# A change to a kernel

A Trainium2 kernel in raw Bass. Each change is traced through the code before it is run; then its result is given, and at the end why.

## The inputs

The reference program's inputs, by name, type and shape:

~~~text
x: float32 [4, 256, 128]
ctx_1024: float32 [4, 1601, 128]
L0_attn_w_attn: float32 [384, 128]
L0_attn_b_attn: float32 [384]
L0_attn_w_proj: float32 [128, 128]
L0_attn_b_proj: float32 [128]
L0_xattn_Wq: float32 [128, 128]
L0_xattn_bq: float32 [128]
L0_xattn_Wk: float32 [128, 128]
L0_xattn_bk: float32 [128]
L0_xattn_Wv: float32 [128, 128]
L0_xattn_bv: float32 [128]
L0_xattn_Wo: float32 [128, 128]
L0_xattn_bo: float32 [128]
L0_ffn_router_w: float32 [128, 8]
L0_ffn_router_b: float32 [8]
L0_ffn_routed_w1: float32 [8, 128, 64]
L0_ffn_routed_w3: float32 [8, 128, 64]
L0_ffn_routed_w2: float32 [8, 64, 128]
L0_ffn_shared_w1: float32 [2, 128, 64]
L0_ffn_shared_w3: float32 [2, 128, 64]
L0_ffn_shared_w2: float32 [2, 64, 128]
~~~

## The kernel

This version passes the check below. Parts that the changes do not touch are left out, as marked.

~~~python
from contextlib import ExitStack
import numpy as np
import concourse.bass as bass
from concourse import mybir
F32 = mybir.dt.float32
BF16 = mybir.dt.bfloat16
ALU = mybir.AluOpType
ACT = mybir.ActivationFunctionType
AX = mybir.AxisListType
B, T, C, S = 4, 256, 128, 1601
H = 16
D = C // H
P = 128
NT = T // P
NC = -(-S // P)
LAST = S - (NC - 1) * P
G = 4
HG = H // G
NP = H // 2
E_RT, E_SH, HID = 8, 2, 64
NB = (E_RT + E_SH) * HID // P
NB_RT = E_RT * HID // P
KEEP = 50
ROUNDS = 7
DUMMY = ROUNDS * 8 - KEEP
TOP = 2
GDUMMY = 8 - TOP
SCALE = float(1.0 / np.sqrt(np.float32(D)))
EPS = 1e-5
BIG = 1.0e30
TAKEN = -3.0e38
TAKEN_BELOW = -2.0e38
PARTS = 6
HEAD_ROWS = PARTS * D
QK_ROWS = 2 * HEAD_ROWS
VH = D + 1
VROW = H * VH
ALL_ROWS = QK_ROWS + 2
W_QKV, W_PROJ, W_XQ, W_XK, W_XV, W_XO = 0, 3 * C, 4 * C, 5 * C, 6 * C, 7 * C
W_R = 8 * C
W_1 = W_R + E_RT
W_3 = W_1 + NB * P
W_2 = W_3 + NB * P
W_ALL = W_2 + NB * P
B_Q, B_XQ, B_K, B_XK = range(4)
R_V, R_PROJ, R_XV, R_XO, R_R = 0, C, 2 * C, 3 * C, 4 * C
R_ALL = 4 * C + E_RT
PIECES = [(0, 401), (401, 400), (801, 400), (1201, 400)]
KBANKS = [(0, 512), (512, 512), (1024, 512), (1536, S - 1536)]
VGROUPS = [range(0, 4), range(4, 8), range(8, 12), range(12, 13)]
class Stage:
    def __init__(self, sem, per):
        self.sem, self.per = sem, per
    def now(self, b, n=None):
        return b * self.per + (self.per if n is None else n)
    def last(self, b, n=None):
        return (b - 1) * self.per + (self.per if n is None else n)
def wait_past(eng, sem, value):
    if value > 0:
        eng.wait_ge(sem, value)
class Slots:
    def __init__(self, filled, emptied, jobs, unsignalled=()):
        self.n = len(filled)
        self.jobs = jobs
        self.index = {job: i for i, job in enumerate(jobs)}
        self.filled_sems, self.emptied_sems = filled, emptied
        assert len(self.index) == len(jobs)
        self.fills, count = {}, [0] * self.n
        for i, (step, b) in enumerate(jobs):
            count[i % self.n] += step[0] not in unsignalled
            self.fills[step, b] = count[i % self.n]
    def at(self, job, b):
        return self.index[job, b] % self.n
    def use(self, job, b):
        return self.index[job, b] // self.n + 1
    def filled(self, job, b):
        return self.filled_sems[self.at(job, b)]
    def emptied(self, job, b):
        return self.emptied_sems[self.at(job, b)]
    def wait_filled(self, eng, job, b):
        eng.wait_ge(self.filled(job, b), self.fills[job, b])
    def wait_emptied(self, eng, job, b):
        eng.wait_ge(self.emptied(job, b), self.use(job, b))
    def wait_free(self, eng, job, b):
        wait_past(eng, self.emptied(job, b), self.use(job, b) - 1)
def build(nc, x, ctxT, w_all, col_bias, row_bias, out):
    with ExitStack() as ctx:
        def sb(name, shape, dt=F32):
            return ctx.enter_context(nc.sbuf_tensor(name, shape, dt))
        def ps(name, shape):
            return ctx.enter_context(nc.psum_tensor(name, shape, F32))
        def sem(name):
            return ctx.enter_context(nc.semaphore(name))
        w = sb("w", [P, W_ALL])
        colb = sb("colb", [P, 4])
        colbs = sb("colbs", [P, 2])
        rowb = sb("rowb", [P, R_ALL])
        ident = sb("ident", [P, P])
        neg_before = sb("neg_before", [P, P])
        neg_ones = sb("neg_ones", [P, P])
        earlier = sb("earlier", [P, NT, T])
        acausal = sb("acausal", [P, NT, T])
        off_diag = sb("off_diag", [P, NT, T])
        minus_half = sb("minus_half", [P, NT, 1])
        expert_rows = sb("expert_rows", [E_RT, NB_RT, P])
        xin = sb("xin", [P, NT, C])
        xb = sb("xb", [P, NT, C])
        ctx_sb = sb("ctx_sb", [P, S])
        stats = sb("stats", [P, 3, NT, 6])
        mv = sb("mv", [P, 3, NT, 2])
        rstd = sb("rstd", [P, 3, NT, 1])
        var_eps = sb("var_eps", [P, 3, NT, 1])
        xn = sb("xn", [P, 3, NT, C])
        xnT = sb("xnT", [P, 3, T])
        qk = [sb("qk", [P, 2, T]), sb("q2", [P, 1, T])]
        qk_part = [sb("qk_part", [P, 3, 2, T], BF16), sb("q2_part", [P, 3, 1, T], BF16)]
        Qs = sb("Qs", [P, NP, 2, T], BF16)
        Ks = sb("Ks", [P, NP, T], BF16)
        Vs = sb("Vs", [P, NT * VROW + 32 - VH])
        S0 = sb("S0", [P, NT, T])
        nff = sb("nff", [P, NT, T + DUMMY])
        top = sb("top", [P, 2, NT, T + DUMMY])
        top8 = sb("top8", [P, NT, 8])
        bias = sb("bias", [P, NT, T])
        biasT = sb("biasT", [P, 3 * P])
        junk = sb("junk", [P, 2, NT, T])
        ones = junk[:].bitcast(BF16).rearrange("p i t n -> p (i t n)")[0:2, 0:S]
        smax = sb("smax", [P, NT, H])
        sm_neg = sb("sm_neg", [H, T])
        sm_part = sb("sm_part", [H, 2, T], BF16)
        biased = sb("biased", [P, 2, HG * T])
        probs = sb("probs", [P, 4, HG * T])
        yT = {k: sb(k + "yT", [P, G, T]) for k in "sx"}
        rden = {k: sb(k + "rden", [P, NT, H]) for k in "sx"}
        yrow = {k: sb(k + "yrow", [P, NT, C]) for k in "sx"}
        ycT = {k: sb(k + "ycT", [P, T]) for k in "sx"}
        x1 = sb("x1", [P, NT, C])
        x1b = sb("x1b", [P, 2, NT, C])
        kf = sb("kf", [P, S])
        k_part = sb("k_part", [P, 3, S], BF16)
        Kx = sb("Kx", [P, NP, S], BF16)
        Qx = [sb(f"Qx{i}", [P, NP, 2, T], BF16) for i in range(2)]
        Vx = sb("Vx", [P, 2, NC * VROW + 32 - VH])
        xmax4 = sb("xmax4", [P, 2, NT, HG, 4])
        xmax = sb("xmax", [P, 2, NT, HG])
        xm_neg = sb("xm_neg", [HG, T])
        xm_part = sb("xm_part", [HG, 2, 2, T], BF16)
        x2 = sb("x2", [P, NT, C])
        logits = sb("logits", [P, NT, E_RT + GDUMMY])
        ranked = sb("ranked", [P, NT, E_RT + GDUMMY])
        best8 = sb("best8", [P, NT, 8])
        neg_best = sb("neg_best", [P, NT, 1])
        eg = sb("eg", [P, NT, E_RT])
        egm = sb("egm", [P, NT, E_RT])
        gates = sb("gates", [P, NT, E_RT])
        gsum = sb("gsum", [P, NT, 1])
        grec = sb("grec", [P, NT, 1])
        gatesT = sb("gatesT", [E_RT, T])
        en = sb("en", [P, 2, T])
        sg = sb("sg", [P, 2, T])
        h13 = sb("h13", [P, 2, 2, T])
        hT = sb("hT", [P, NB, T])
        xout = sb("xout", [P, NT, C])
        scr_q = nc.dram_tensor("scr_q", (H, D, 6, T), BF16, kind="Internal").ap()
        scr_q2 = nc.dram_tensor("scr_q2", (H, D, 6, T), BF16, kind="Internal").ap()
        scr_k = nc.dram_tensor("scr_k", (H, D, 6, T), BF16, kind="Internal").ap()
        scr_xk = [nc.dram_tensor(f"scr_xk{b}", (H, D, 6, S), BF16, kind="Internal").ap() for b in range(B)]
        p_sc = [ps(f"p_sc{i}", [P, 2, 512]) for i in range(2)]
        p_pv = ps("p_pv", [P, 512])
        p_r = [ps(f"p_r{i}", [P, 512]) for i in range(3)]
        N = G * NC
        prep = [(0, "load"), (1, ("stats", 0)), (2, ("norm", 0)), (3, "xn1T"), (5, "qk"), (15, "v"), (20, "xb")]
        prep += [(6 + i, ("split", 0, i)) for i in range(4)] + [(6 + n, ("k", n)) for n in range(4)]
        prep += [(10, "qk_write"), (12, "qk_read")] + [(10 + 3 * i, ("k_split", i)) for i in range(4)]
        prep += [(14, "score0"), (15, "ff")] + [(16 + r, ("top", r)) for r in range(ROUNDS)]
        prep += [(23, "drop"), (24, "bias"), (25, "biasT")]
        prep += [(26 + h // 2, ("smax", h)) for h in range(H)] + [(34, "smT"), (35, "sm_split"), (36, "sm_send")]
        prep += [(41 + 2 * g, ("ssum", g)) for g in range(G)]
        prep += [(38 + i, ("sscore", i)) for i in range(G * NT)] + [(39 + i, ("sexp", i)) for i in range(G * NT)]
        prep += [(22, "k_write")]
        prep += [(49 + t, ("sy", t)) for t in range(NT)] + [(51, "sycT"), (52, "sproj"), (53, ("stats", 1)),
                                                            (54, ("norm", 1)), (55, "xn2T"), (56, "q2")]
        prep += [(57 + i, ("split", 1, i)) for i in range(4)] + [(61, "q2_write"), (62, "q2_read")]
        tail = [(3 + t, ("xy", t)) for t in range(NT)] + [(5, "xycT"), (6, "xproj"), (7, ("stats", 2)),
                                                          (8, ("norm", 2)), (9, "xn3T"), (11, "router"), (12, "gate1"),
                                                          (13, "gate2"), (14, "gate3"), (15, "gatesT")]
        tail += [(16 + 2 * n, ("h13", n)) for n in range(NB)] + [(17 + 2 * n, ("en1", n)) for n in range(NB)]
        tail += [(18 + 2 * n, ("h", n)) for n in range(NB)] + [(19 + 2 * n, ("gate", n)) for n in range(NB_RT)]
        tail += [(28, "ffn"), (29, "store")]
        pieces = [("xmax", g, t, j, n) for g in range(G) for t in range(NT) for j in range(HG)
                  for n in range(len(PIECES))]
        PG = len(pieces) // G
        LEAD, TURN = PG + 10, 3
        FIRST = -(-LEAD * N // len(pieces)) + 64
        EARLY = 12
        events = []
        for b in range(B):
            t0 = N * b
            start = t0 - FIRST - (EARLY if b else 0)
            events += [(start + t, 1, step, b) for t, step in prep]
            events += [(start + (11 if b < 2 else 48) + n, 1, ("vx", n), b) for n in range(len(VGROUPS))]
            for g in range(G):
                t = t0 - N + NC * (g + 1) + 1 if b else start + 30
                events.append((t, 1, ("kx_read", g), b))
                events.append((t0 + NC * (g + 1) + 1, 1, ("keep", g), b))
            for i in range(N):
                g, c = divmod(i, NC)
                events.append((t0 + i, 0, ("score", g, c), b))
                events.append((t0 + i + 1, 3, ("sum", g, c), b))
            for m, piece in enumerate(pieces):
                at = lambda m: t0 + (m - LEAD) * N / len(pieces)
                events.append((int(at(m) // 1), 2, piece, b))
                if (m + 1) % PG == 0:
                    g = piece[1]
                    events.append((int(at(m) // 1), 2, ("xmax8", g), b))
                    events.append((int(at(m + TURN) // 1), 2.5, ("xmT", g), b))
            events += [(t0 + N + t, 1, step, b) for t, step in tail]
        events.sort(key=lambda e: (e[0], e[1]))
        order = [(step, b) for _, _, step, b in events]
        in_ring = {"xn1T", "xn2T", "xn3T", "qk", "v", "k", "vx", "score0", "ff", "biasT", "smax", "smT", "ssum", "sy",
                   "sycT", "sproj", "q2", "xmax", "xmT", "xy", "xycT", "xproj", "router", "gatesT", "h13", "gate", "ffn"}
        def kind(step):
            return step if isinstance(step, str) else step[0]
        ring_jobs = [(step, b) for step, b in order if kind(step) in in_ring]
        score_jobs = [(step, b) for step, b in order if kind(step) in ("sscore", "score")]
        exp_jobs = [(step, b) for step, b in order if kind(step) in ("sexp", "score")]
        stages = []
        def stage(name, per):
            stages.append(Stage(sem(name), per))
            return stages[-1]
        def slots(name, n, jobs, unsignalled=()):
            return Slots([sem(f"{name}_filled{i}") for i in range(n)], [sem(f"{name}_emptied{i}") for i in range(n)], jobs,
                         unsignalled)
        ring = slots("ring", 3, ring_jobs, unsignalled=("ssum",))
        sc = slots("scores", 2, score_jobs)
        pr = slots("probs", 4, exp_jobs)
        scores_added = stage("scores_added", G * NT)
        def wait_scores_taken(eng, job, b):
            i = sc.index[job, b] - sc.n
            if i >= 0:
                before, bb = score_jobs[i]
                if before[0] == "sscore":
                    eng.wait_ge(scores_added.sem, scores_added.now(bb, before[1] + 1))
                else:
                    pr.wait_filled(eng, before, bb)
        sums_kept = stage("sums_kept", G)
        w_in, rows_set, const_step, consts, colbs_ready, ones_set, ones_in = sem("w_in"), sem("rows_set"), sem("const_step"), sem("consts"), sem("colbs_ready"), sem("ones_set"), sem("ones_in")
        x_in, ctx_in = stage("x_in", 16), stage("ctx_in", 16)
        ln_step = [stage(f"ln{k}_step", 4) for k in range(3)]
        xn_ready = [stage(f"xn{k}_ready", 2) for k in range(3)]
        var_ready = [stage(f"var{k}_ready", 1) for k in range(3)]
        rstd_ready = [stage(f"rstd{k}_ready", 1) for k in range(3)]
        part_step = [stage("qk_part_step", 3), stage("q2_part_step", 3)]
        part_ready = [stage("qk_part_ready", 1), stage("q2_part_ready", 1)]
        sqk_written, sqk_packed = stage("sqk_written", 96), stage("sqk_packed", 48)
        q2_written, q2_packed = stage("q2_written", 48), stage("q2_packed", 32)
        top_step = stage("top_step", 4 * ROUNDS)
        drop_ready, bias_ready = stage("drop_ready", 1), stage("bias_ready", 1)
        smax_first = stage("smax_first", H)
        sm_step, sm_ready, sm_packed = stage("sm_step", 1), stage("sm_ready", 1), stage("sm_packed", 32)
        rden_ready = {k: stage(k + "rden_ready", NT) for k in "sx"}
        xb_ready, x1b_ready = stage("xb_ready", 1), stage("x1b_ready", 1)
        kpart_step, kpart_ready = stage("kpart_step", 3), stage("kpart_ready", 1)
        xk_written = stage("xk_written", 48)
        xk_packed = [stage(f"xk_packed{g}", 16) for g in range(G)]
        xmax_ready = stage("xmax_ready", G)
        xm_step, xm_ready = stage("xm_step", G), stage("xm_ready", G)
        xm_packed = [stage(f"xm_packed{g}", 32) for g in range(G)]
        gate_step, eg_ready, gates_ready = stage("gate_step", 8), stage("eg_ready", 2), stage("gates_ready", 1)
        en_ready, en1_ready = stage("en_ready", NB), stage("en1_ready", NB)
        h_step, h_ready = stage("h_step", 2 * NB), stage("h_ready", NB)
        stored = stage("stored", 16)
        block = ctx.enter_context(nc.Block())
        @block.sync
        def _(sp):
            sp.dma_start(w[:], w_all).then_inc(w_in, 16)
            sp.dma_start(colb[:], col_bias).then_inc(w_in, 16)
            sp.dma_start(rowb[:], row_bias.to_broadcast([P, R_ALL])).then_inc(w_in, 16)
            sp.wait_ge(ones_set, 1)
            for keys, n in ((Ks, T), (Kx, S)):
                sp.dma_start(keys[QK_ROWS:ALL_ROWS], ones[0:2, 0:n].unsqueeze(1).to_broadcast([2, NP, n])).then_inc(ones_in, 16)
            sp.wait_ge(rows_set, 1)
            def to_scratch(scratch, src, repeat, done):
                dst = scratch.rearrange("h d c n -> (h d) c n")
                n = src.shape[-1]
                for k, (c0, width) in enumerate(((0, 3), (3, 2), (5, 1))):
                    part = src[:, k:k + 1, :].to_broadcast([P, width, n]) if repeat else src[:, 0:width, :]
                    sp.dma_start(dst[:, c0:c0 + width, :], part).then_inc(done.sem, 16)
            def keys_from_scratch(dst, scratch, p0, p1, done):
                src = scratch.rearrange("(p s) d c n -> (s d c) p n", s=2)
                sp.dma_start(dst[0:QK_ROWS, p0:p1, :], src[:, p0:p1, :]).then_inc(done.sem, 16)
            def queries_from_scratch(dst, scratch, done):
                src = scratch.rearrange("(p s) d c n -> s (d c) p n", s=2)
                for s in range(2):
                    sp.dma_start(dst[s * HEAD_ROWS:(s + 1) * HEAD_ROWS, :, s, :], src[s]).then_inc(done.sem, 16)
            def max_rows(dst, part, p0, p1, done):
                for r in range(2):
                    row = dst[QK_ROWS + r:QK_ROWS + r + 1, p0:p1].rearrange("o p s n -> o (p s) n")
                    sp.dma_start(row, part[:, r, :]).then_inc(done.sem, 16)
            for step, b in order:
                if step == "load":
                    wait_past(sp, xn_ready[0].sem, xn_ready[0].last(b))
                    wait_past(sp, xb_ready.sem, xb_ready.last(b))
                    sp.dma_start(xin[:], x[b].rearrange("(t p) c -> p t c", p=P)).then_inc(x_in.sem, 16)
                    if b:
                        ring.wait_filled(sp, ("vx", 3), b - 1)
                    sp.dma_start(ctx_sb[:], ctxT[b]).then_inc(ctx_in.sem, 16)
                elif step == "qk_write":
                    sp.wait_ge(part_ready[0].sem, part_ready[0].now(b))
                    to_scratch(scr_q, qk_part[0][:, :, 0, :], True, sqk_written)
                    to_scratch(scr_k, qk_part[0][:, :, 1, :], False, sqk_written)
                elif step == "qk_read":
                    sp.wait_ge(sqk_written.sem, sqk_written.now(b))
                    queries_from_scratch(Qs, scr_q, sqk_packed)
                    keys_from_scratch(Ks, scr_k, 0, NP, sqk_packed)
                elif step == "k_write":
                    sp.wait_ge(kpart_ready.sem, kpart_ready.now(b))
                    to_scratch(scr_xk[b], k_part[:], False, xk_written)
                elif step[0] == "kx_read":
                    g = step[1]
                    sp.wait_ge(xk_written.sem, xk_written.now(b))
                    if b:
                        sc.wait_filled(sp, ("score", g, NC - 1), b - 1)
                    keys_from_scratch(Kx, scr_xk[b], 2 * g, 2 * g + 2, xk_packed[g])
                elif step == "sm_send":
                    sp.wait_ge(sm_ready.sem, sm_ready.now(b))
                    max_rows(Qs, sm_part, 0, NP, sm_packed)
                elif step == "q2_write":
                    sp.wait_ge(part_ready[1].sem, part_ready[1].now(b))
                    to_scratch(scr_q2, qk_part[1][:, :, 0, :], True, q2_written)
                elif step == "q2_read":
                    sp.wait_ge(q2_written.sem, q2_written.now(b))
                    sp.wait_ge(rows_set, 3)
                    if b > 1:
                        sc.wait_filled(sp, ("score", G - 1, NC - 1), b - 2)
                    queries_from_scratch(Qx[b % 2], scr_q2, q2_packed)
                elif step[0] == "xmT":
                    g = step[1]
                    sp.wait_ge(xm_ready.sem, xm_ready.now(b, g + 1))
                    max_rows(Qx[b % 2], xm_part[:, g % 2], 2 * g, 2 * g + 2, xm_packed[g])
                elif step == "store":
                    ring.wait_emptied(sp, "ffn", b)
                    sp.dma_start(out[b].rearrange("(t p) c -> p t c", p=P), xout[:]).then_inc(stored.sem, 16)
            sp.wait_ge(stored.sem, stored.now(B - 1))
        @block.gpsimd
        def _(pool):
            count = [0]
            def step(ins):
                count[0] += 1
                ins.then_inc(const_step, 1)
                pool.wait_ge(const_step, count[0])
            nc.gpsimd.memset(ident[:], 0.0)
            nc.gpsimd.memset(neg_before[:], -1.0)
            nc.gpsimd.memset(neg_ones[:], -1.0)
            nc.gpsimd.memset(earlier[:], 1.0)
            nc.gpsimd.memset(acausal[:], 0.0)
            nc.gpsimd.memset(off_diag[:], -BIG)
            nc.gpsimd.memset(expert_rows[:], 1.0)
            nc.gpsimd.memset(Vs[:], 0.0)
            nc.gpsimd.memset(minus_half[:], -0.5)
            nc.gpsimd.memset(nff[:, :, T:], 1.0)
            nc.gpsimd.memset(logits[:, :, E_RT:], 3.0e38)
            step(nc.gpsimd.memset(Vx[:], 0.0))
            nc.gpsimd.memset(Vs[:, 0:NT * VROW].rearrange("p (h d) -> p h d", d=VH)[:, :, D:VH], 1.0)
            for i in range(2):
                nc.gpsimd.memset(Vx[:, i, 0:NC * VROW].rearrange("p (h d) -> p h d", d=VH)[:, :, D:VH], 1.0)
            nc.gpsimd.affine_select(out=ident[:], in_=ident[:], compare_op=ALU.not_equal, fill=1.0, base=0,
                                    pattern=[[-1, P]], channel_multiplier=1)
            nc.gpsimd.affine_select(out=neg_before[:], in_=neg_before[:], compare_op=ALU.is_gt, fill=0.0, base=0,
                                    pattern=[[1, P]], channel_multiplier=-1)
            nc.gpsimd.affine_select(out=acausal[:], in_=acausal[:], compare_op=ALU.is_ge, fill=-BIG, base=0,
                                    pattern=[[P, NT], [-1, T]], channel_multiplier=1)
            nc.gpsimd.affine_select(out=off_diag[:], in_=off_diag[:], compare_op=ALU.not_equal, fill=0.0, base=0,
                                    pattern=[[P, NT], [-1, T]], channel_multiplier=1)
            step(nc.gpsimd.affine_select(out=earlier[:], in_=earlier[:], compare_op=ALU.is_gt, fill=0.0, base=0,
                                         pattern=[[P, NT], [-1, T]], channel_multiplier=1))
            nc.gpsimd.memset(earlier[:, :, 0:1], 0.0)
            step(nc.gpsimd.affine_select(out=expert_rows[:], in_=expert_rows[:], compare_op=ALU.is_ge, fill=0.0,
                                         base=0, pattern=[[P, NB_RT], [1, P]], channel_multiplier=-HID))
            nc.gpsimd.affine_select(out=expert_rows[:], in_=expert_rows[:], compare_op=ALU.is_ge, fill=0.0,
                                    base=HID - 1, pattern=[[-P, NB_RT], [-1, P]],
                                    channel_multiplier=HID).then_inc(consts, 1)
            pool.wait_ge(w_in, 48)
            def row(r0):
                return rowb[:, r0:r0 + C].unsqueeze(1).to_broadcast([P, NT, C])
            for step, b in order:
                if step[0] == "stats":
                    k = step[1]
                    pool.wait_ge(ln_step[k].sem, ln_step[k].now(b))
                    nc.gpsimd.tensor_scalar(var_eps[:, k], mv[:, k, :, 1:2], EPS, None, ALU.add).then_inc(var_ready[k].sem, 1)
                    pool.wait_ge(var_ready[k].sem, var_ready[k].now(b))
                    nc.gpsimd.tensor_tensor(rstd[:, k], var_eps[:, k], minus_half[:], ALU.pow).then_inc(rstd_ready[k].sem, 1)
                elif step == "xb":
                    pool.wait_ge(x_in.sem, x_in.now(b))
                    if b:
                        ring.wait_emptied(pool, "sproj", b - 1)
                    nc.gpsimd.tensor_tensor(xb[:], xin[:], row(R_PROJ), ALU.add).then_inc(xb_ready.sem, 1)
                elif step[0] == "k_split":
                    i = step[1]
                    if i == 0:
                        for n in range(1, 4):
                            ring.wait_emptied(pool, ("k", n), b)
                        wait_past(pool, xk_written.sem, xk_written.last(b))
                        nc.gpsimd.tensor_copy(k_part[:, 0, :], kf[:]).then_inc(kpart_step.sem, 1)
                        continue
                    pool.wait_ge(kpart_step.sem, kpart_step.now(b, i))
                    if i == 1:
                        nc.gpsimd.tensor_tensor(kf[:], kf[:], k_part[:, 0, :], ALU.subtract).then_inc(kpart_step.sem, 1)
                    elif i == 2:
                        nc.gpsimd.tensor_copy(k_part[:, 1, :], kf[:]).then_inc(kpart_step.sem, 1)
                    else:
                        nc.gpsimd.tensor_tensor(k_part[:, 2, :], kf[:], k_part[:, 1, :],
                                                ALU.subtract).then_inc(kpart_ready.sem, 1)
                elif step == "sm_split":
                    ring.wait_emptied(pool, "smT", b)
                    nc.gpsimd.tensor_copy(sm_part[:, 0, :], sm_neg[:]).then_inc(sm_step.sem, 1)
                    pool.wait_ge(sm_step.sem, sm_step.now(b))
                    nc.gpsimd.tensor_tensor(sm_part[:, 1, :], sm_neg[:], sm_part[:, 0, :],
                                            ALU.subtract).then_inc(sm_ready.sem, 1)
                elif step == "q2":
# ... lines 421 to 423 left out
                    nc.gpsimd.tensor_tensor(x1b[:, b % 2], x1[:], row(R_XO), ALU.add).then_inc(x1b_ready.sem, 1)
                elif step[0] == "xmT":
                    g = step[1]
                    ring.wait_emptied(pool, step, b)
# ... lines 428 to 439 left out
                elif step[0] == "h":
# ... lines 441 to 445 left out
                    pool.wait_ge(h_step.sem, h_step.now(b, 2 * n + 2))
                    nc.gpsimd.tensor_tensor(sg[:, k, :] if n < NB_RT else hT[:, n, :], h13[:, k, 1, :], sg[:, k, :],
                                            ALU.mult).then_inc(h_ready.sem, 1)
        @block.tensor
        def _(pe):
            pe.wait_ge(w_in, 48)
            pe.wait_ge(consts, 1)
            def turn(job, src, b):
                ring.wait_free(pe, job, b)
                for t in range(NT):
                    last = pe.transpose(p_r[ring.at(job, b)][0:src.shape[2], t * P:(t + 1) * P], src[:, t, :], ident[:])
                last.then_inc(ring.filled(job, b), 1)
            def sums(out_ps, V, probs_at, rows, g, k, lo, width, first, last_k):
                for j in range(HG):
                    v0 = k * VROW + (HG * g + j) * VH
                    mm = pe.matmul(out_ps[32 * j:32 * j + 32, lo:lo + width], V[0:rows, v0:v0 + 32],
                                   probs[0:rows, probs_at, j * width:(j + 1) * width], start=first, stop=last_k,
                                   skip_group_check=True)
                return mm
            for step, b in order:
                name = kind(step)
                o = p_r[ring.at(step, b)] if name in in_ring else None
                if name == "xn1T":
                    pe.wait_ge(xn_ready[0].sem, xn_ready[0].now(b))
# ... lines 470 to 525 left out
                elif name == "sscore":
# ... lines 527 to 530 left out
                    wait_scores_taken(pe, step, b)
                    lo, width = (0, T) if k == 0 else (P, T - P)
                    for j in range(2):
                        mm = pe.matmul(p_sc[sc.at(step, b)][:, j, 0:2 * width], Ks[0:ALL_ROWS, 2 * g + j, k * P:(k + 1) * P],
                                       Qs[0:ALL_ROWS, 2 * g + j, :, lo:lo + width], start=True, stop=True)
                    mm.then_inc(sc.filled(step, b), 1)
                elif name == "ssum":
# ... lines 538 to 540 left out
                    for k in range(NT):
                        job = ("sexp", NT * g + k)
                        pr.wait_filled(pe, job, b)
                        lo, width = (0, T) if k == 0 else (P, T - P)
                        mm = sums(o, Vs, pr.at(job, b), P, g, k, lo, width, k == 0, k == NT - 1)
                        if k < NT - 1:
                            mm.then_inc(pr.emptied(job, b), 1)
                    mm.then_inc(pr.emptied(job, b), 1)
                elif name in ("sy", "xy"):
                    t = step[1]
                    ring.wait_free(pe, step, b)
                    if name == "xy":
                        pe.wait_ge(sums_kept.sem, sums_kept.now(b))
                    else:
                        for g in range(G):
                            ring.wait_emptied(pe, ("ssum", g), b)
# ... lines 557 to 563 left out
                elif name in ("sproj", "xproj"):
                    ring.wait_emptied(pe, name[0] + "ycT", b)
                    ring.wait_free(pe, step, b)
                    w0 = W_PROJ if name == "sproj" else W_XO
                    for t in range(NT):
                        mm = pe.matmul(o[:, t * C:(t + 1) * C], ycT[name[0]][:, t * P:(t + 1) * P], w[:, w0:w0 + C],
# ... lines 570 to 579 left out
                elif name == "xmax":
# ... lines 581 to 588 left out
                    pe.matmul(o[:, 0:width], Qx[b % 2][0:QK_ROWS, h // 2, h % 2, t * P:(t + 1) * P],
                              Kx[0:QK_ROWS, h // 2, k0:k0 + width], start=True, stop=True).then_inc(ring.filled(step, b), 1)
                elif name == "xmT":
                    g = step[1]
                    pe.wait_ge(xmax_ready.sem, xmax_ready.now(b, g + 1))
                    turn(step, xmax[:, g % 2], b)
                elif name == "score":
                    _, g, c = step
                    rows = min(P, S - c * P)
# ... lines 598 to 600 left out
                    for j in range(2):
                        mm = pe.matmul(p_sc[sc.at(step, b)][0:rows, j, :], Kx[0:ALL_ROWS, 2 * g + j, c * P:c * P + rows],
                                       Qx[b % 2][0:ALL_ROWS, 2 * g + j, :, :], start=True, stop=True)
                    mm.then_inc(sc.filled(step, b), 1)
                elif name == "sum":
                    _, g, c = step
                    job = ("score", g, c)
                    if c == 0:
                        wait_past(pe, sums_kept.sem, sums_kept.now(b, g))
# ... lines 610 to 613 left out
                    pr.wait_filled(pe, job, b)
                    mm = sums(p_pv, Vx[:, b % 2], pr.at(job, b), min(P, S - c * P), g, c, 0, T, c == 0, c == NC - 1)
                    mm.then_inc(pr.emptied(job, b), 1)
                elif name == "xn3T":
# ... lines 618 to 653 left out
        def _(act):
            act.wait_ge(w_in, 48)
            act.wait_ge(colbs_ready, 1)
            def evacuate(dst, job, width, b, parts=P, **kw):
                ring.wait_filled(act, job, b)
                nc.scalar.activation(dst, p_r[ring.at(job, b)][0:parts, 0:width], kw.pop("func", ACT.Copy), **kw).then_inc(
                    ring.emptied(job, b), 1)
            for step, b in order:
                name = kind(step)
                if name in ("xn1T", "xn2T", "xn3T"):
                    evacuate(xnT[:, int(name[2]) - 1], step, T, b)
                elif name == "qk":
                    ring.wait_filled(act, step, b)
                    o = p_r[ring.at(step, b)]
                    nc.scalar.activation(qk[0][:, 0, :], o[:, 0:T], ACT.Identity, bias=colbs[:, B_Q:B_Q + 1], scale=SCALE)
                    nc.scalar.activation(qk[0][:, 1, :], o[:, T:2 * T], ACT.Identity,
# ... lines 670 to 678 left out
                elif name == "sexp":
                    i = step[1]
                    width = T if i % NT == 0 else T - P
                    act.wait_ge(scores_added.sem, scores_added.now(b, i + 1))
                    pr.wait_free(act, step, b)
                    nc.scalar.activation(probs[:, pr.at(step, b), 0:HG * width], biased[:, i % 2, 0:HG * width],
                                         ACT.Exp).then_inc(pr.filled(step, b), 1)
                elif name == "ssum":
                    pr.wait_emptied(act, ("sexp", NT * step[1] + NT - 1), b)
                    nc.scalar.activation(yT["s"][:, step[1], :], p_r[ring.at(step, b)][:, 0:T],
                                         ACT.Copy).then_inc(ring.emptied(step, b), 1)
                elif name in ("sycT", "xycT"):
                    evacuate(ycT[name[0]][:], step, T, b)
                elif name == "q2":
                    evacuate(qk[1][:, 0, :], step, T, b, func=ACT.Identity, bias=colbs[:, B_XQ:B_XQ + 1], scale=SCALE)
                elif name == "xmT":
                    g = step[1]
                    if g or b:
                        act.wait_ge(xm_ready.sem, xm_ready.now(b, g))
                    evacuate(xm_neg[:], step, T, b, parts=HG, scale=-1.0)
                elif name == "score":
                    _, g, c = step
                    rows = min(P, S - c * P)
                    sc.wait_filled(act, step, b)
                    pr.wait_free(act, step, b)
                    nc.scalar.activation(probs[0:rows, pr.at(step, b), :],
                                         p_sc[sc.at(step, b)][0:rows].rearrange("p s n -> p (s n)"),
                                         ACT.Exp).then_inc(pr.filled(step, b), 1)
                elif name == "keep":
                    g = step[1]
                    pr.wait_emptied(act, ("score", g, NC - 1), b)
                    nc.scalar.activation(yT["x"][:, g, :], p_pv[:, 0:T], ACT.Copy).then_inc(sums_kept.sem, 1)
                elif name == "gate2":
# ... lines 712 to 717 left out
                elif name == "h13":
                    n = step[1]
                    ring.wait_filled(act, step, b)
                    if n >= 2:
                        act.wait_ge(en1_ready.sem, en1_ready.now(b, n - 1))
                        act.wait_ge(h_ready.sem, h_ready.now(b, n - 1))
                    o = p_r[ring.at(step, b)]
                    nc.scalar.activation(en[:, n % 2, :], o[:, 0:T], ACT.Exp, scale=-1.0).then_inc(en_ready.sem, 1)
                    nc.scalar.activation(h13[:, n % 2].rearrange("p i n -> p (i n)"), o[:],
                                         ACT.Copy).then_inc(ring.emptied(step, b), 1)
        @block.vector
        def _(dve):
# ... lines 730 to 734 left out
            def heads_from(ps, r0, rows, m):
                return (ps[0:rows, 0:m * C].rearrange("p (t h d) -> p t h d", t=m, d=D),
                        rowb[0:rows, r0:r0 + C].rearrange("p (h d) -> p h d", d=D).unsqueeze(1).to_broadcast([rows, m, H, D]))
            for step, b in order:
                name = kind(step)
                o = p_r[ring.at(step, b)] if name in in_ring else None
                if name == "stats":
                    k = step[1]
                    src = (xin, x1, x2)[k]
                    s = ln_step[k]
                    if k == 0:
                        dve.wait_ge(x_in.sem, x_in.now(b))
                    else:
                        ring.wait_emptied(dve, ("sproj", "xproj")[k - 1], b)
                    for t in range(NT):
# ... lines 750 to 763 left out
                elif name == "split":
# ... lines 765 to 775 left out
                    elif i == 2:
                        nc.vector.tensor_copy(qk_part[k][:, 1], qk[k][:]).then_inc(s.sem, 1)
                    else:
                        nc.vector.tensor_tensor(qk_part[k][:, 2], qk[k][:], qk_part[k][:, 1],
                                                ALU.subtract).then_inc(part_ready[k].sem, 1)
# ... lines 781 to 790 left out
                elif name == "vx":
# ... lines 792 to 794 left out
                    if b > 1:
                        pr.wait_emptied(dve, ("score", G - 1, NC - 1), b - 2)
                    v, r = heads_from(o, R_XV, rows, m)
                    dst = Vx[0:rows, b % 2, c0 * VROW:(c0 + m) * VROW].rearrange("p (t h d) -> p t h d", t=m, d=VH)
# ... lines 799 to 808 left out
                elif name == "top":
# ... lines 810 to 812 left out
                    for t in range(NT):
                        src = nff[:, t, :] if r == 0 else top[:, (r - 1) % 2, t, :]
                        if r:
                            dve.wait_ge(top_step.sem, top_step.now(b, 4 * r - 1 + t))
                        nc.vector.max(top8[:, t, :], src).then_inc(top_step.sem, 1)
                    for t in range(NT):
                        src = nff[:, t, :] if r == 0 else top[:, (r - 1) % 2, t, :]
                        dve.wait_ge(top_step.sem, top_step.now(b, 4 * r + t + 1))
                        nc.vector.match_replace(top[:, r % 2, t, :], top8[:, t, :], src, TAKEN).then_inc(top_step.sem, 1)
# ... lines 822 to 843 left out
                elif name == "sscore":
                    i = step[1]
                    k = i % NT
                    width = T if k == 0 else T - P
                    sc.wait_filled(dve, step, b)
                    if i == 0:
# ... lines 850 to 855 left out
                    nc.vector.tensor_tensor(biased[:, i % 2, 0:HG * width].rearrange("p (s q n) -> p s q n", s=2, q=2),
                                            p_sc[sc.at(step, b)][:, :, 0:2 * width].rearrange("p s (q n) -> p s q n", q=2),
                                            biasT[:, k * T:k * T + width].unsqueeze(1).unsqueeze(1).to_broadcast(four),
                                            ALU.add).then_inc(scores_added.sem, 1)
# ... lines 860 to 875 left out
                elif name == "xmax":
                    _, g, t, j, n = step
                    ring.wait_filled(dve, step, b)
                    nc.vector.tensor_reduce(xmax4[:, g % 2, t, j, n:n + 1], o[:, 0:PIECES[n][1]], AX.X,
                                            ALU.max).then_inc(ring.emptied(step, b), 1)
                elif name == "xmax8":
                    g = step[1]
                    ring.wait_emptied(dve, ("xmax", g, NT - 1, HG - 1, 3), b)
# ... lines 884 to 934 left out
def kernel(x, ctx_1024, L0_attn_w_attn, L0_attn_b_attn, L0_attn_w_proj, L0_attn_b_proj, L0_xattn_Wq, L0_xattn_bq,
# ... lines 936 to 940 left out
    def wide(routed, shared):
        both = np.concatenate([np.asarray(routed), np.asarray(shared)], 0)
        return both.transpose(1, 0, 2).reshape(C, -1)
# ... lines 944 to 959 left out
    args = [nc.dram_tensor(k, v.shape, mybir.dt.from_np(v.dtype), kind="ExternalInput").ap() for k, v in arrays.items()]
    args.append(nc.dram_tensor("out_x", (B, T, C), F32, kind="ExternalOutput").ap())
# ... lines 962 to 964 left out
~~~

## The check

Each version is built for the chip and then run in the instruction-level simulator with its race detector on. The run must end, and the outputs must be finite and agree with the reference within bounds. A version can fail by a data race, a semaphore race, a deadlock, NaN or inf, wrong values, a read of memory that it has not written, or a refusal by the build. The simulator fills memory that was never written with NaN and refuses most reads of bytes that still belong to an earlier tile.

## Change 1, to the kernel above

~~~diff
--- before.py
+++ after.py
@@ -196,25 +196,25 @@
         events = []
         for b in range(B):
             t0 = N * b
-            start = t0 - FIRST - (EARLY if b else 0)
+            start = t0 - FIRST - (EARLY if b else 0) + .7
             events += [(start + t, 1, step, b) for t, step in prep]
             events += [(start + (11 if b < 2 else 48) + n, 1, ("vx", n), b) for n in range(len(VGROUPS))]
             for g in range(G):
                 t = t0 - N + NC * (g + 1) + 1 if b else start + 30
                 events.append((t, 1, ("kx_read", g), b))
-                events.append((t0 + NC * (g + 1) + 1, 1, ("keep", g), b))
+                events.append((t0 + NC * (g + 1) + 1.9, 1, ("keep", g), b))
             for i in range(N):
                 g, c = divmod(i, NC)
                 events.append((t0 + i, 0, ("score", g, c), b))
-                events.append((t0 + i + 1, 3, ("sum", g, c), b))
+                events.append((t0 + i + 1 + .5, 3, ("sum", g, c), b))
             for m, piece in enumerate(pieces):
                 at = lambda m: t0 + (m - LEAD) * N / len(pieces)
-                events.append((int(at(m) // 1), 2, piece, b))
+                events.append((at(m), 2, piece, b))
                 if (m + 1) % PG == 0:
                     g = piece[1]
-                    events.append((int(at(m) // 1), 2, ("xmax8", g), b))
-                    events.append((int(at(m + TURN) // 1), 2.5, ("xmT", g), b))
-            events += [(t0 + N + t, 1, step, b) for t, step in tail]
+                    events.append((at(m), 2, ("xmax8", g), b))
+                    events.append((at(m + TURN), 2.5, ("xmT", g), b))
+            events += [(t0 + N + t + .7, 1, step, b) for t, step in tail]
         events.sort(key=lambda e: (e[0], e[1]))
         order = [(step, b) for _, _, step, b in events]
         in_ring = {"xn1T", "xn2T", "xn3T", "qk", "v", "k", "vx", "score0", "ff", "biasT", "smax", "smT", "ssum", "sy",
~~~

### Trace

1. The hunk, line by line, all inside the list of events.
   - `start` gains .7, so every prep step, every `vx` and b = 0's `kx_read` sit at an integer + .7.
   - `keep` moves from +1 to +1.9. It touches `p_pv`, `yT["x"]` and `sums_kept`.
   - `sum` moves from +1 to +1.5. It touches `p_pv`, the probs slots and `sums_kept`.
   - `xmax`, `xmax8` and `xmT` lose their rounding down. They touch the ring, `xmax4`, `xmax` and `xm_*`.
   - `tail` gains .7.
   - No buffer, shape or semaphore is added. `order`, and the job lists derived from it, change.

2. Constants. H = 16, G = 4, HG = 4, NT = 2, NC = ceil(1601/128) = 13, so N = 52. Pieces number 4·2·4·4 = 128, PG = 32, LEAD = 42. FIRST = ceil(42·52/128) + 64 = ceil(17.06) + 64 = 82. `t0` is 0, 52, 104, 156. `start` is -81.3 for b = 0, then 52 - 82 - 12 + .7 = -41.3, then 10.7 and 62.7.

3. How order matters. Every engine walks the one list `order`. If each wait refers to work earlier in the list, no cycle can form. The question for each moved event is whether some wait now refers to a later event.

4. Pieces. Group g of batch b starts at t0 + (32g - 42)·0.40625 = t0 + 13g - 17.06. For g = 0 the last piece is m = 31, at t0 - 4.47. `xmax8` has the same time and priority, and it is appended after the piece; the sort is stable, so it follows. `xmT` is at (34 - 42)·0.40625 = -3.25, and `score(0, 0)` is at t0. For g = 3: xmT at +35.75, score at +39. Keys arrive before pieces: b = 0 has `kx_read` at -51.3 against -17.06, and b > 0 has it at t0 + 13g - 38 against t0 + 13g - 17.06. The maxima still precede the scores that need them.

5. Probs slots around the mix of `sexp` and `score`. For b = 1, `sexp i` is at -2.3 + i and `ssum g` at -0.3 + 2g; for b = 0, `score c` is at c and sum c at c + 1.5. The exp jobs run s0, s1, s2, c0, s3, c1, s4, c2, s5, c3, and so on, over four slots.
   - s3 (0.7) needs s0 emptied: ssum 0 at -0.3.
   - s4 (1.7) needs s2: ssum 1 is also at 1.7, and `prep` lists `ssum` before `sexp`, so it comes first. Its input s3 is at 0.7.
   - c2 (2) needs c0: sum 0 at 1.5.
   - c3 (3) needs c1: sum 1 at 2.5.
   - s6 (3.7) needs s4: ssum 2 at 3.7, listed first.
   All these waits point backward in the list. `wait_scores_taken` looks two score jobs back, for example c2 → c1's exp at 1, also backward. This part closes.

6. `sum` against `keep`. PE, on the first sum of a group:
   `if c == 0: wait_past(pe, sums_kept.sem, sums_kept.now(b, g))`
   Stage per = 4, so `now(0, 1)` = 1. The only printed increment is ACT's `keep`: `nc.scalar.activation(yT["x"][:, g, :], p_pv[:, 0:T], ACT.Copy).then_inc(sums_kept.sem, 1)`.
   Before: sum(1, 0) of b = 0 had i = 13, key (14, 3); keep(0) had key (13 + 1, 1) = (14, 1). Keep came first.
   After: sum(1, 0) has 13 + 1 + .5 = 14.5; keep(0) has 14.9. The wait now points forward in the list.

7. Is a forward wait fatal by itself? PE and ACT are separate streams. PE stops at 14.5 until ACT reaches 14.9. ACT's keep(0) waits only for the probs slot of score(0, 12) to be emptied, by sum(0, 12) at 12 + 1.5 = 13.5, already issued by PE. So ACT gets through unless one of its steps with keys between 14.5 and 14.9 needs PE work also listed after 14.5. The question becomes what lies in that interval.

8. Steps at 14.7, b = 1: prep t = 14.7 + 41.3 = 56. Prep holds `(56, "q2")`. So the list holds, in order, sum(1, 0) of b = 0 at 14.5, `q2` of b = 1 at 14.7, keep(0) of b = 0 at 14.9.
   `q2` is in `in_ring`. ACT handles it with `evacuate(qk[1][:, 0, :], step, T, b, func=ACT.Identity, ...)`, and `evacuate` begins `ring.wait_filled(act, job, b)`. `unsignalled` names only `ssum`, so that wait needs the fill of this very job counted in `fills`.
   PE's own lines for `q2` lie in the part left out. PE's only loop printed is `for step, b in order`, and the result lands in the PSUM tile `p_r` that ACT reads as a projection, so the fill belongs to PE's `q2` step, at 14.7.

9. Following it through:
   - PE at sum(1, 0) waits for `sums_kept` ≥ 1 and does not reach `q2`.
   - ACT at `q2` of b = 1 waits for the ring slot that PE's `q2` fills and does not reach keep(0).
   - keep(0) would have made `sums_kept` 1.
   Could an earlier ring job satisfy ACT's wait? `fills[job]` counts all signalled jobs of that slot up to and including this one, so the value before it is one short. Nothing else raises `sums_kept`. The cycle is PE → ACT → PE, with no timing in it. Did the old order avoid it? There the order was keep(0) and q2 at (14, 1), both ahead of sum(1, 0) at (14, 3), so PE issued `q2` before stopping.

10. Other windows, briefly. The same inversion stands at every group: 27.5/27.9, 40.5/40.9, and for g = 3, keep at 53.9 against sum(0, 0) of b = 1 at 53.5. At 27.7, b = 2's prep is t = 17, a `top` step on DVE. At 40.7, b = 2's prep is t = 30, two `smax` steps whose evacuation lines are left out. The run stops at 14.5 to 14.9 in any case.
   `tail` for b = 0 starts with `xy` at 52 + 3.7 = 55.7, after keep(3) at 53.9, so its wait for `sums_kept.now` points backward.

11. Would a race appear sooner? Reads and writes of `p_pv` are still held by `sums_kept` and `pr.wait_emptied`; slots are recomputed from the new `order` by the same `Slots` code; `xm_part` and `Qx` keep their waits. Each printed wait in the part before 14.5 still names a value of the producer's own stage. No unordered access appears from the printed lines.

12. Weighing. The inverted wait of step 6 with `q2` of b = 1 between it and `keep` is a cycle on every schedule, at the first group boundary of batch 0, before any output is stored. Nothing printed fails earlier. The forecast is that PE and ACT wait on each other for ever.

Verdict before the run: it deadlocks (chance of passing: 3 in 100).

### Result

The version deadlocked.

~~~text
DeadlockException: Deadlock detected!
simulate(): machine quiescent with 10 timeline(s) still parked — deadlock:
  Core 0: ACT waits for PE, PE waits for ACT.
  Core 0: ACT is stuck at I-4805 (Activation, kernel.py:659): ring_filled1 (Sem101) is 47 and must be >= 48. PE I-1384 (Matmult, kernel.py:578) would add 1, but comes 7 instructions after I-1375, where PE is stuck; 197 more instructions would add to it.
  Core 0: PE is stuck at I-1375 (EventSemaphore, just before kernel.py:461): sums_kept (Sem119) is 0 and must be >= 1. ACT I-4807 (Activation, kernel.py:710) would add 1, but comes 1 instruction after I-4805, where ACT is stuck; 15 more instructions would add to it.
  Core 0: SP is stuck at I-133 (DMACopy, kernel.py:288): q2_part_ready (Sem144) is 1 and must be >= 2. DVE I-6330 (TensorTensor, kernel.py:779) would add 1, but comes 19 instructions after I-6294, where DVE is stuck; 2 more instructions would add to it.
  Core 0: DVE is stuck at I-6294 (TensorReduce, kernel.py:879): ring_filled0 (Sem100) is 54 and must be >= 55. PE I-1381 (Matmult, kernel.py:589) would add 1, but comes 5 instructions after I-1375, where PE is stuck; 195 more instructions would a
~~~

## Trying a fix

Steps 6 to 9 found this fault: PE I-1375 is the first sum of group 1, held by sums_kept at 0 of 1; ACT I-4805 is q2, held by ring_filled1 at 47 of 48; I-4807 is keep. The SP and DVE lines follow from it, the latter cut off.

~~~diff
--- before.py
+++ after.py
@@ -203,5 +203,5 @@
                 t = t0 - N + NC * (g + 1) + 1 if b else start + 30
                 events.append((t, 1, ("kx_read", g), b))
-                events.append((t0 + NC * (g + 1) + 1.9, 1, ("keep", g), b))
+                events.append((t0 + NC * (g + 1) + 1.4, 1, ("keep", g), b))
             for i in range(N):
                 g, c = divmod(i, NC)
~~~

Each keep now sits at +1.4, after its group's last sum at +.5 and before the next group's first sum at +1.5, batch boundaries included. Both waits point backward, so the cycle goes at all groups. The finer order of pieces, prep and tail stays. No count or buffer changes. The probs, scores and key waits recounted also point backward; the remaining risk is a left-out wait that the finer order inverts, which the stop at 14.5 hid. Chance of passing: 88 in 100.

The patched version passed the check.

The run confirms that moving `keep` alone to +1.4 is enough for the check; the patched version was not run on a chip. The patch cures the fault, at every group boundary, since all of them share the one line. It gives up only the +1.9 key of `keep` and leaves the rest of the change in place. The risk the forecast named, a left-out wait that the finer order inverts, did not show.

## Why change 1 failed

Each engine walks the one list `order`, so a wait on an entry listed later can block for ever; this comes from the code. Before the change the integer keys tied at each group boundary, and priority 1 of `keep` against 3 of `sum` kept the producer first. A chip would hang too: the Trainium skill's page "Debugging Trainium Hangs" lists an unsatisfiable set of semaphore waits as a cause.

The trace in hindsight. The forecast was right, by the true cause: steps 6, 8 and 9 decide the case and hold. PE's issue of `q2` rested on left-out lines; the message supports it, since a PE Matmult after the stuck instruction would add the missing fill. The later windows of step 10 were never reached in the failing version. For g = 3 the printed lines already close a cycle: `ssum` 1 of b = 2 falls at 10.7 + 43 = 53.7, between the sum at 53.5 and the keep at 53.9, and ACT waits there for PE's own `ssum` step. The windows at 27.7 and 40.7 stay open. Step 11 found no race in the printed lines; the failing run stopped on the deadlock first, and the patched version passed with the race detector on.

To carry over. When event keys that build a shared issue order are shifted, recompute each consumer's key against the producer of the semaphore it waits on. If the wait now points forward, list every step that falls between the two on the producer's engine, the producing step included, and ask which of them needs work that the blocked engine issues after its wait, directly or through another engine.
